# A change to a kernel

A Trainium2 kernel in raw Bass. Each change is traced through the code before it is run; then its result is given, and at the end why.

## The inputs

From the reference program:

~~~python
kernel_name = 'mk_flamingo_gated_d1_seqx_r4_4389c5'
~~~

The reference program's inputs, by name, type and shape:

~~~text
x: float32 [8, 256, 256]
ctx_1024: float32 [8, 256, 256]
mask_BxS2_bf1: bool [8, 256]
mask_BxSxS2_bf1: bool [8, 256, 256]
g_xattn: float32 [1]
g_ffn: float32 [1]
L0_xattn_Wq: float32 [256, 256]
L0_xattn_Wk: float32 [256, 256]
L0_xattn_Wv: float32 [256, 256]
L0_xattn_Wo: float32 [256, 256]
L0_xattn_bo: float32 [256]
L0_ffn_clip_x: float32 [1]
L0_ffn_clip_down: float32 [1]
L0_ffn_w_gate: float32 [704, 256]
L0_ffn_w_up: float32 [704, 256]
L0_ffn_w_down: float32 [256, 704]
~~~

## The kernel

This version passes the check below. Parts that the changes do not touch are left out, as marked.

~~~python
from contextlib import ExitStack
import concourse.bass as bass
from concourse import mybir
P = 128
ALU = mybir.AluOpType
ACT = mybir.ActivationFunctionType
AX = mybir.AxisListType
# ... lines 8 to 13 stand in the diff
EPS = 1e-5
class Chain:
    def __init__(self, engine, sem):
        self.engine, self.sem, self.base, self.n = engine, sem, 0, 0
    def then(self, instruction):
        instruction.then_inc(self.sem, 1)
        self.n += 1
        return self.base + self.n
    def wait(self):
        self.engine.wait_ge(self.sem, self.base + self.n)
    def step(self, instruction):
        self.then(instruction)
        self.wait()
    def loop(self, i, per_iteration):
        self.before = self.base + self.n
        self.per = per_iteration
        self.base, self.n = self.before + i * per_iteration, 0
    def end(self, iterations):
        assert self.n == self.per, (self.n, self.per)
        self.base, self.n = self.before + iterations * self.per, 0
def flamingo_block(nc, x, ctx_in, mask_rows, mask_full, g_xattn, g_ffn, Wq, Wk, Wv, Wo, bo,
                   clip_x, clip_down, w_gate, w_up, w_down, out):
    B, S, E = x.shape
    I = w_gate.shape[0]
    H = 16
    D = E // H
    EC = E // P
    QC = S // P
    NT = B * QC
    T = B * S
    IC = -(-I // P)
    ILAST = I - (IC - 1) * P
    GROUPS = H // 4
    TERM_GROUPS = ((0, 3, 0), (3, 2, 1), (5, 1, 2))
    HI, MID, LO = (0, 2), (1, 1), (2, 0)
    KR = 6 * D
    KM = KR + 2
# ... lines 51 to 56 left out
    DVE_AT = {("rec", 0): 12, ("div", 0): 13, ("rec", 1): 14, ("div", 1): 14, ("rec", 2): H, ("div", 2): H + 1,
              ("div", 3): H + 5, ("rec", 3): H + 4, "residual": H + 8, ("stats", 0): H + 10, ("stats", 1): H + 11,
# ... lines 59 to 62 left out
    assert E == 2 * P and S == 2 * P and D == 16 and CW == 512
    scratch = nc.dram_tensor("qk_parts", (B, 2, 3, E, S), BF16).ap()
# ... lines 65 to 67 left out
    with ExitStack() as stack:
# ... lines 69 to 72 left out
        def sem(name):
            return stack.enter_context(nc.semaphore(name))
        x_rows = sb("x_rows", [P, NT, E])
        w_t = sb("w_t", [P, 4, EC, E])
        v_all = sb("v_all", [P, NT, E])
# ... lines 78 to 80 left out
        wgu_rows = sb("wgu_rows", [P, 2, IC, E])
        wd_rows = sb("wd_rows", [P, EC, I])
        wgu_b = sb("wgu_b", [P, 2, IC, E], BF16)
        wd_b = sb("wd_b", [P, EC, I], BF16)
        wgu_t = sb("wgu_t", [P, 2, EC, IC * P], BF16)
        wd_t = sb("wd_t", [P, IC, E], BF16)
        ident_f = sb("ident_f", [P, P])
        ident_b = sb("ident_b", [P, P], BF16)
        ones_f = sb("ones_f", [P, P])
        tg_bo = sb("tg_bo", [P, E])
        wd_scale = sb("wd_scale", [P, E])
        wd_diag = sb("wd_diag", [P, EC, P])
# ... lines 93 to 125 left out
        k_st = big[:, words:2 * words].bitcast(BF16).rearrange("p (a h s) -> p a h s", a=2, h=H)
        ctx_rows = big[:, 2 * words:2 * words + 2 * QC * E].rearrange("p (a c e) -> p a c e", a=2, c=QC)
# ... lines 128 to 135 left out
        w_rows = part(4 * EC * E, True).rearrange("p (w c e) -> p w c e", w=4, c=EC)
        xn = part(2 * QC * E).rearrange("p (a c e) -> p a c e", a=2, c=QC)
# ... lines 138 to 142 left out
        att = part(2 * QC * E).rearrange("p (a c e) -> p a c e", a=2, c=QC)
        att_t = part(EC * S).rearrange("p (c s) -> p c s", c=EC)
        centred = part(QC * E).rearrange("p (c e) -> p c e", c=QC)
        xq = part(2 * CT * E, True).rearrange("p (a t e) -> p a t e", a=2, t=CT)
        xq_b = part(CT * E // 2).bitcast(BF16).rearrange("p (t e) -> p t e", t=CT)
# ... lines 148 to 155 left out
        bank_o = pb("bank_o", [P, 512])
        bank_m = pb("bank_m", [P, 512])
        spare = (bank_o, bank_m)
# ... lines 159 to 166 left out
        idents, consts, ones_rows = sem("idents"), sem("consts"), sem("ones_rows")
        w_tr, w_ready = sem("w_tr"), sem("w_ready")
# ... lines 169 to 179 left out
        w_scaled, w_rounded, w_whole = sem("w_scaled"), sem("w_rounded"), sem("w_whole")
        wq_tr, wq_ready = sem("wq_tr"), sem("wq_ready")
        diag_ready, diag_done, wd_scale_ready = sem("diag_ready"), sem("diag_done"), sem("wd_scale_ready")
        a_done, max_done = sem("a_done"), sem("max_done")
        mt_done, mf_done, mp_done = sem("mt_done"), sem("mf_done"), sem("mp_done")
        s_done, exp_done = sem("s_done"), sem("exp_done")
        v_ready = sem("v_ready")
        pv_done, ot_done = sem("pv_done"), sem("ot_done")
        ot_tr, nrm_done = sem("ot_tr"), sem("nrm_done")
        at_tr, at_done = sem("at_tr"), sem("at_done")
# ... lines 190 to 197 stand in the diff
        gate_done, up_done, silu_done, h_done = sem("gate_done"), sem("up_done"), sem("silu_done"), sem("h_done")
        pad_zero, h_scale_ready = sem("pad_zero"), sem("h_scale_ready")
        y_rounded, y_free, hq_ready = sem("y_rounded"), sem("y_free"), sem("hq_ready")
        down_done, y_scaled, out_ready = sem("down_done"), sem("y_scaled"), sem("out_ready")
        out_last = sem("out_last")
        dve_chain, pool_chain = sem("dve_chain"), sem("pool_chain")
        G, CLIP, TG, EXPC, SIG = (scal[:, n:n + 2] for n in (0, 2, 4, 6, 8))
        AMAX, S_X, INV_X, HMAX, S_H, INV_H, OUT_S, PSUM_, PALL, TMP, TMP2 = (scal[:, n:n + 1] for n in range(10, 21))
        block = stack.enter_context(nc.Block())
        def tiles(b):
            return slice(QC * b, QC * b + QC) if isinstance(b, int) else bass.ds(b * QC, QC)
        def tile(t):
            return slice(t, t + 1) if isinstance(t, int) else bass.ds(t, 1)
# ... lines 211 to 227 left out
        def pairs(engine, first, last, step):
            with engine.Fori(0, (last - first + 1) // 2) as i:
# ... lines 230 to 232 left out
        def _(sp):
# ... lines 234 to 257 left out
            for b in range(5, B):
                x_load(b)
            w_load(sp, 3, Wo)
            def stack_load(b, p, half):
# ... lines 262 to 264 left out
                for at, n, k in TERM_GROUPS:
                    sp.dma_start(q_st[at * D:(at + n) * D, p, h], parts_of[0][0:n * D, h]).then_inc(done, 16)
                    sp.dma_start(k_st[at * D:(at + n) * D, p, h], parts_of[1][k * D:(k + n) * D, h]
                                 ).then_inc(done, 16)
            def max_rows(b, p, half):
                sp.wait_ge(mp_done, 2 * b + half + 1)
                for k in range(2):
                    sp.dma_start(q_st[KR + k:KR + k + 1, p, HH * half:HH * half + HH],
                                 max_parts[:, half, k]).then_inc(max_in[half], 16)
            for b in range(B):
# ... lines 275 to 281 left out
                if b + 4 < B:
# ... lines 283 to 287 left out
            for p in range(2):
                sp.wait_ge(parts_out[p], 16 + 16 * B // 2)
            def step(b, p, i=None, ahead=True, after=True):
                max_rows(b, p, 1)
                if after:
                    sp.wait_ge(s_done, H * b + HH)
                    stack_load(b + 2, p, 0)
                if ahead:
                    max_rows(b + 1, 1 - p, 0)
                if after:
                    sp.wait_ge(s_done, H * b + H)
                    stack_load(b + 2, p, 1)
# ... lines 300 to 304 left out
            with sp.Fori(0, B - 1) as b:
                sp.wait_ge(out_ready, b + 1)
                sp.dma_start(out_dram[:, tiles(b)], x_rows[:, tiles(b)]).then_inc(stored, 16)
            sp.wait_ge(out_last, 1)
            sp.dma_start(out_dram[:, tiles(B - 1)], x_rows[:, tiles(B - 1)]).then_inc(stored, 16)
            sp.wait_ge(stored, 16 * B)
        @block.gpsimd
        def _(pool):
            chain = Chain(pool, pool_chain)
            pool.memset(ident_f[:], 0.0).then_inc(idents, 1)
            pool.memset(ident_b[:], 0.0).then_inc(idents, 1)
            pool.wait_ge(idents, 2)
# ... lines 317 to 322 stand in the diff
            pool.wait_ge(pad_zero, 1)
            def rstd(y, var, v, t, out):
                alone(pool)
                chain.step(pool.tensor_scalar(v, var, EPS, None, ALU.add))
                chain.step(pool.tensor_tensor(y, v, minus_half[:], ALU.pow))
                chain.step(pool.tensor_tensor(t, v, y, ALU.mult))
                chain.step(pool.tensor_tensor(v, t, y, ALU.mult))
                alone(pool)
                chain.step(pool.tensor_scalar(t, v, -0.5, 1.5, ALU.mult, ALU.add))
                alone(pool)
                return pool.tensor_tensor(out, y, t, ALU.mult)
            def project_rstd(b, p, i=None):
                pool.wait_ge(stats_done, b + 1)
                rstd(rs1[:, p], mv1[:, p, :, 1], newton[:, 0], newton[:, 1], rs1[:, p]).then_inc(rstd_done, 1)
            def lo_parts(b, p):
                for w in range(2):
                    pool.wait_ge(mid_done, 2 * b + w + 1)
                    pool.tensor_tensor(parts[:, p, w, LO[w]], resid[:, p, w], parts[:, p, w, MID[w]],
                                       ALU.subtract).then_inc(lo_done, 1)
            def project(b, p, i=None):
                project_rstd(b + 3, 1 - p)
                lo_parts(b, p)
# ... lines 345 to 353 stand in the diff
                project(i * 2 + 1, 1)
            chain.end(2)
            def v_copy(b, p):
                alone(pool)
                pool.tensor_copy(v_cur[:, p, :, :, 0:D],
                                 v_all[:, tiles(b)].rearrange("p c (h d) -> p c h d", h=H)).then_inc(v_ready, 1)
            def max_split(b, half):
                pool.wait_ge(mf_done, 2 * b + half + 1)
                alone(pool)
                chain.step(pool.tensor_copy(max_parts[:, half, 0], max_f[:, half]))
                pool.tensor_tensor(max_parts[:, half, 1], max_f[:, half], max_parts[:, half, 0],
                                   ALU.subtract).then_inc(mp_done, 1)
            def second_norm(b, centre=True):
                pool.wait_ge(means_done, b + 1)
                alone(pool)
                if centre:
                    pool.tensor_tensor(centred[:], x_rows[:, tiles(b)],
                                       mv2_now[:, :, 0:1].to_broadcast([P, QC, E]), ALU.subtract
# ... lines 372 to 374 left out
                rstd(newton[:, 2], mv2_now[:, :, 1], newton[:, 0], newton[:, 1], rs2[:, tiles(b)]).then_inc(rs2_ready, 1)
            def step(b, p, i=None, first=False, ahead=True):
                if not first:
                    pool.wait_ge(max_in[1], 32 * b)
                max_split(b, 1)
                pool.tensor_tensor(x_rows[:, tiles(b)], x_rows[:, tiles(b)],
                                   tg_bo[:].unsqueeze(1).to_broadcast([P, QC, E]), ALU.add
                                   ).then_inc(x_res_ready, 1)
                if ahead:
                    if not first:
                        pool.wait_ge(pv_done, GROUPS * b)
                    v_copy(b + 1, 1 - p)
                    pool.wait_ge(max_in[0], 32 * (b + 1))
                    max_split(b + 1, 0)
                if not first:
                    second_norm(b - 1)
            project(4, 0)
            lo_parts(5, 1)
# ... lines 393 to 398 stand in the diff
            pool.wait_ge(tg_ready, 1)
            step(0, 0, first=True)
            with pool.Fori(0, 3) as i:
                chain.loop(i, 16)
                step(i * 2 + 1, 1)
                step(i * 2 + 2, 0)
# ... lines 405 to 412 stand in the diff
                for t in tiles_of:
                    i = n * CT + t
                    done = pool.tensor_scalar(xq[:, n % 2, t], x_rows[:, i], mv2[:, i, 0:1], rs2[:, i:i + 1],
                                              ALU.subtract, ALU.mult)
                done.then_inc(pool_x, 1)
            pool.wait_ge(scale_ready, 1)
            pool.wait_ge(xq_ready, 1)
            over_scale(2, (0, 1))
            over_scale(2, (2, 3))
            for n in range(NCH):
                for m, c in enumerate(POOL_CHUNKS):
                    pool.wait_ge(silu_done, n * IC + c + 4)
                    pool.wait_ge(up_copied, 2 * n + m + 1)
                    pool.tensor_tensor(h_all[:, c, n * CW:(n + 1) * CW], up_scaled[:], silu[:, 1], ALU.mult
                                       ).then_inc(pool_h_done, 1)
# ... lines 428 to 433 stand in the diff
                                   ).then_inc(out_ready, 1)
        @block.scalar
        def _(act):
            ctx_load(act, 0)
            w_load(act, 1, Wk)
            w_load(act, 2, Wv)
            act.dma_start(mask_u8[:], mask_full.rearrange("b (c p) s -> p (b c) s", p=P)).then_inc(mask_in, 16)
            act.sem_inc(silu_done, 3)
            def weight_copy(n):
                act.wait_ge(w_tr, n + 1)
# ... lines 444 to 450 left out
                done.then_inc(w_ready, 1)
# ... lines 452 to 454 left out
            def project(b, p, j, ahead=True, pieces=(0, 0, 0)):
                for w, done in enumerate((q_done, k_done)):
                    act.wait_ge(done, b + 1)
                    if w == 0:
                        act.wait_ge(parts_out[p], 16 * j + 16)
                    act.activation(parts[:, p, w, HI[w]], bank_a[:, w], ACT.Copy).then_inc(hi_done, 1)
                    if w == 0:
                        round_weights(pieces[0], pieces[1])
                for w in range(2):
                    act.wait_ge(res_done, 2 * b + w + 3)
                    act.activation(parts[:, p, w, MID[w]], resid[:, p, w], ACT.Copy).then_inc(mid_done, 1)
                    if w == 0:
                        act.wait_ge(v_done, b + 1)
                        act.activation(v_all[:, tiles(b)], bank_o[:].rearrange("p (c e) -> p c e", c=QC), ACT.Copy
                                       ).then_inc(v_stored, 1)
                if ahead:
                    xt_copy(b + 2, p)
                round_weights(pieces[1], pieces[2])
# ... lines 473 to 478 left out
            def max_copy(b, half, start=False):
# ... lines 480 to 482 left out
                act.activation(max_f[:, half], bank_m[0:HH, 0:S], ACT.Copy).then_inc(mf_done, 1)
# ... lines 484 to 492 left out
            def mask_biases(b):
                act.wait_ge(mask_in, 16)
                t = bass.ds(b * (2 * QC), 2 * QC)
                act.activation(mask_bias[:, t], mask_u8[:, t], ACT.Identity, scale=MASKED, bias=minus_masked[:]
                               ).then_inc(mask_ready, 1)
            def project_and_mask(b, p, j):
                project(b, p, j)
# ... lines 500 to 505 left out
            project(4, 0, 2)
            act.wait_ge(ffn_w_in, 80)
            project(5, 1, 2, pieces=(0, 3, 5))
            max_copy(0, 0, True)
            project(6, 0, 3, ahead=False, pieces=(5, 8, 10))
            project(7, 1, 3, ahead=False, pieces=(10, 12, 14))
            def exp(b, h, start):
                act.wait_ge(s_done, H * b + h + 1)
                if not (start and h < HH):
                    act.wait_ge(pv_done, GROUPS * b + h // 4 - 1)
                act.activation(p_buf[:, h % HH], bank_a[:, h % 2].rearrange("p (c s) -> p c s", c=QC), ACT.Exp,
                               scale=SCALE).then_inc(exp_done, 1)
            def ot_copy(b, g, start=False):
                act.wait_ge(pv_done, GROUPS * b + g + 1)
                if not start:
                    act.wait_ge(ot_tr, GROUPS * b + g - 1)
                act.activation(o_t[:, g % 2], bank_o[:, 0:S], ACT.Copy).then_inc(ot_done, 1)
            def att_copy(b):
                act.wait_ge(at_tr, b + 1)
                act.activation(att_t[:], bank_m[:].rearrange("p (c s) -> p c s", c=EC), ACT.Copy
                               ).then_inc(at_done, 1)
            def ffn_weights(n):
# ... lines 528 to 535 left out
                elif n < 9:
                    c = 2 * (n - 6)
                    w = 2 if n < 8 else 1
                    act.activation(wd_t[:, c:c + w], bank[:, 0:w * E].rearrange("p (c e) -> p c e", c=w),
                                   ACT.Copy).then_inc(wq_ready, 1)
                else:
                    act.activation(wd_t[0:ILAST, IC - 1], bank[0:ILAST, 0:E], ACT.Copy).then_inc(wq_ready, 1)
# ... lines 543 to 551 left out
            def step(b, p, i=None, first=False, ahead=True):
                for h in range(H):
                    exp(b, h, first)
                    for what, of, _ in at_head(ACT_AT, h, b, p, first, ahead):
                        other(what, of, first)
                    if not ahead and h >= HH:
                        ffn_weights(h - HH)
# ... lines 559 to 567 left out
            act.wait_ge(scale_ready, 1)
            def xq_copy(n):
                act.wait_ge(xq_tr, n + 1)
                act.activation(xq_t[:, :, bass.ds(n * CW, CW)],
                               bank_m[:].bitcast(BF16).rearrange("p (k t) -> p k t", k=EC), ACT.Copy
# ... lines 573 to 592 left out
            with act.Fori(0, NCH - 1) as n:
# ... lines 594 to 596 left out
            with act.Fori(0, NCH) as n:
                for q in range(CT):
                    t = n * CT + q
                    act.wait_ge(y_free, t + 1)
                    act.activation(h_round[:, q], h_all[:, :, bass.ds(t * P, P)], ACT.Identity,
                                   scale=INV_H, bias=magic[:]).then_inc(y_rounded, 1)
        @block.vector
        def _(dve):
# ... lines 605 to 608 left out
            dve.memset(ones_f[:], 1.0).then_inc(consts, 1)
            for s, n in ((res_done, 2), (v_stored, 1), (h_done, 2), (pool_h_done, 1), (y_free, CT), (y_scaled, 4)):
                dve.sem_inc(s, n)
            def stats(b, p, j):
                dve.wait_ge(x_in[p], j * 16 + 16)
                alone(dve)
                for c in range(QC):
                    chain.then(dve.bn_stats(stats1[:, p, c], x_rows[:, tile(b * QC + c)]))
                chain.wait()
                alone(dve)
                for c in range(QC):
                    done = dve.bn_aggr(mv1[:, p, c], stats1[:, p, c])
                done.then_inc(stats_done, 1)
# ... lines 622 to 627 left out
            def ctx_copy(b, p):
                dve.wait_ge(ct_done, b + 1)
                dve.tensor_copy(ctx_t[:, p], bank_b[:, 2 + p]).then_inc(ctx_t_ready, 1)
            def maxima(b, p, h, bank):
                dve.wait_ge(a_done, H * b + h + 1)
                dve.tensor_reduce(neg_max[:, p, :, h], bank.rearrange("p (c s) -> p c s", c=QC),
                                  axis=AX.X, op=ALU.max, negate=True).then_inc(max_done, 1)
            def project(b, p, j, xs=True, st=True, heads=None):
                if xs:
                    normalise(b + 2, p)
                if st:
                    stats(b + 3, 1 - p, j + 1 + p)
                for w in range(2):
                    dve.wait_ge(hi_done, 2 * b + w + 1)
                    dve.tensor_tensor(resid[:, p, w], bank_a[:, w], parts[:, p, w, HI[w]], ALU.subtract
                                      ).then_inc(res_done, 1)
                    if heads:
                        maxima(0, 0, heads[w], bank_m[:])
                if heads:
                    maxima(0, 0, heads[2], bank_m[:])
                if xs:
                    ctx_copy(b + 2, p)
                if heads:
                    maxima(0, 0, heads[3], bank_m[:])
            def mask_sums(n):
                dve.wait_ge(mask_in, 16)
                t = bass.ds(n * (NT // 4), NT // 4)
                chain.then(dve.tensor_reduce(mask_sum[:, t], mask_u8[:, t], axis=AX.X, op=ALU.add))
            def weight_amax(g):
                dve.wait_ge(ffn_w_in, 80)
                chain.then(dve.tensor_reduce(w_amax[:, bass.ds(g * IC, IC - 1)], wgu_rows[:, tile(g), 0:IC - 1].squeeze(1),
                                             axis=AX.X, op=ALU.max, apply_absolute_value=True))
                chain.then(dve.tensor_reduce(w_amax[0:ILAST, bass.ds(g * IC + (IC - 1), 1)],
                                             wgu_rows[0:ILAST, tile(g), IC - 1].squeeze(1),
                                             axis=AX.X, op=ALU.max, apply_absolute_value=True))
# ... lines 663 to 672 stand in the diff
                chain.loop(i, 8)
                project(i * 2, 0, i)
                mask_sums(i * 2)
                project(i * 2 + 1, 1, i)
                mask_sums(i * 2 + 1)
                weight_amax(i)
            chain.end(2)
            dve.wait_ge(pad_in, 16)
            dve.tensor_copy(pad_f[:], pad_u8[:]).then_inc(pad_ready, 1)
            chain.wait()
            dve.tensor_reduce(mask_all[:], mask_sum[:], axis=AX.X, op=ALU.min).then_inc(all_ready, 1)
            project(4, 0, 2, heads=range(0, 4))
            chain.step(dve.tensor_reduce(w_amax[:, 2 * IC:], wd_rows[:], axis=AX.X, op=ALU.max, apply_absolute_value=True))
            chain.step(dve.tensor_scalar(w_scale[:], w_amax[:], 1.0 / QMAX, None, ALU.mult))
            dve.reciprocal(w_inv[:], w_scale[:]).then_inc(w_scaled, 1)
            project(5, 1, 2, st=False, heads=range(4, 8))
            dve.wait_ge(tanhs, 2)
            dve.tensor_scalar(tg_bo[:], tg_bo[:], TG[:, 0:1], None, ALU.mult).then_inc(tg_ready, 1)
            chain.step(dve.tensor_scalar(EXPC, EXPC, 1.0, None, ALU.add))
            chain.then(dve.reciprocal(SIG, EXPC))
            dve.wait_ge(full_counted, 1)
            chain.step(dve.tensor_tensor(poison[:], mask_sum[:], bank_o[:, 0:NT], ALU.min))
            chain.step(dve.reciprocal(poison[:], poison[:]))
            chain.step(dve.tensor_scalar(poison[:], poison[:], 0.0, None, ALU.mult))
            dve.tensor_reduce(PSUM_, poison[:], axis=AX.X, op=ALU.add).then_inc(poison_sum, 1)
            dve.tensor_scalar(gate_x[:], poison[:], TG[:, 0:1], None, ALU.add).then_inc(gate_ready, 1)
            dve.tensor_copy(full_rows[:], bank_o[:, NT:NT + 1]).then_inc(full_ready, 1)
            project(6, 0, 3, xs=False, st=False, heads=range(8, 12))
            project(7, 1, 3, xs=False, st=False, heads=range(12, 16))
            rows = bank_m[:, 0:QC * P].rearrange("p (c h x) -> p c h x", c=QC, h=4)
            def reciprocals(b, g):
                dve.wait_ge(ot_tr, GROUPS * b + g + 1)
                chain.then(dve.reciprocal(rec[:, g % 2], rows[:, :, :, D]))
            def divide(b, p, g):
                chain.wait()
                dve.tensor_tensor(att[:, p, :, 4 * D * g:4 * D * (g + 1)].rearrange("p c (h d) -> p c h d", h=4),
                                  rows[:, :, :, 0:D],
                                  rec[:, g % 2].unsqueeze(3).to_broadcast([P, QC, 4, D]), ALU.mult
                                  ).then_inc(nrm_done, 1)
            def residual(b):
                dve.wait_ge(x_res_ready, b + 1)
                dve.wait_ge(wo_done, b + 1)
                for c in range(QC):
                    t = tile(b * QC + c)
                    done = dve.scalar_tensor_tensor(x_rows[:, t].squeeze(1), bank_m[:, c * E:(c + 1) * E],
                                                    gate_x[:, t], x_rows[:, t].squeeze(1), ALU.mult, ALU.add)
# ... lines 719 to 723 left out
            def row_means(b):
                chain.wait()
                dve.wait_ge(rs2_ready, b + 1)
# ... lines 727 to 730 left out
            def row_maxima(b):
                if isinstance(b, int) and b == B - 1:
                    dve.wait_ge(means_done, B)
# ... lines 734 to 738 left out
                dve.tensor_reduce(row_max[:, tiles(b)], centred[:], axis=AX.X, op=ALU.max, apply_absolute_value=True
                                  ).then_inc(row_done, 1)
            def whole_weights(u):
                ranges = ((wgu_b[:, :, 0:IC - 1], wgu_rows[:, :, 0:IC - 1]),
                          (wgu_b[0:ILAST, :, IC - 1], wgu_rows[0:ILAST, :, IC - 1]), (wd_b[:], wd_rows[:]))
                if u == 0:
                    dve.wait_ge(w_rounded, 2 * IC + EC)
                    for whole, rounded in ranges:
                        chain.then(dve.tensor_scalar(whole, rounded, -MAGIC, None, ALU.add))
# ... lines 748 to 752 left out
                if u == 3:
                    for c in range(EC):
                        done = dve.tensor_scalar(wd_diag[:, c], ident_f[:], w_scale[:, 2 * IC + c:2 * IC + c + 1],
                                                 None, ALU.mult)
                    done.then_inc(diag_ready, 1)
            def other(what, b, p):
# ... lines 759 to 764 left out
                elif what[0] == "stats":
# ... lines 766 to 770 left out
            def step(b, p, first=False, ahead=True):
                for h in range(H):
                    for what, of, q in at_head(DVE_AT, h, b, p, first):
                        other(what, of, q)
                    if ahead:
                        maxima(b + 1, 1 - p, h, bank_b[:, h % 4])
                    elif h % 2:
                        whole_weights(h // 2)
            step(0, 0, first=True)
            with dve.Fori(0, 3) as i:
                chain.loop(i, 12)
                step(i * 2 + 1, 1)
                step(i * 2 + 2, 0)
            chain.end(3)
# ... lines 785 to 803 stand in the diff
            def quantise(n, a):
                dve.wait_ge(xq_tr, n)
                if isinstance(n, int):
                    dve.wait_ge(x_over_scale, 1)
                else:
                    dve.wait_ge(pool_x, n * 2 - 2)
                chain.then(dve.tensor_scalar(xq_b[:], xq[:, tile(a)].squeeze(1), MAGIC, MAGIC, ALU.add, ALU.subtract))
            def clip():
                chain.wait()
                dve.tensor_scalar(xq_b[:], xq_b[:], QMAX, -QMAX - 1, ALU.min, ALU.max).then_inc(xq_ready, 1)
            for t in range(CT):
# ... lines 815 to 817 left out
            chain.then(dve.tensor_scalar(xq_b[:], xq[:, 0], MAGIC, MAGIC, ALU.add, ALU.subtract))
# ... lines 819 to 824 left out
            def h_maximum(n, c):
# ... lines 826 to 830 left out
                chain.then(dve.tensor_reduce(h_max[0:r, tile(u)], h_all[0:r, c, bass.ds(n * CW, CW)], axis=AX.X, op=ALU.max,
                                             apply_absolute_value=True))
            def products(n, ahead=False):
                for c, maxima_of in zip(DVE_CHUNKS, ((), (0,), (2, 1), (3,))):
# ... lines 835 to 837 left out
                    dve.scalar_tensor_tensor(h_all[0:r, c, bass.ds(n * CW, CW)], up_banks[c % 3][0:r],
# ... lines 839 to 842 left out
                    if ahead and c == 3:
                        quantise(n + 2, n)
                    if ahead and c == IC - 1:
                        clip()
                h_maximum(n, IC - 1)
                h_maximum(n, 4)
            with dve.Fori(0, 2) as n:
                chain.loop(n, IC + 1)
                products(n, ahead=True)
            chain.end(2)
            products(2)
# ... lines 854 to 861 stand in the diff
            chain.then(dve.tensor_scalar(wd_scale[:], wd_scale[:], OUT_S, None, ALU.mult))
            def whole(b):
                def round_tile(i):
                    dve.wait_ge(y_rounded, i + 1)
                    dve.tensor_scalar(hq[:, :, i * P:(i + 1) * P], h_round[:, i % CT], -MAGIC, None, ALU.add
                                      ).then_inc(y_free, 1)
                def clip_tile(i):
                    t = slice(i * P, (i + 1) * P)
                    dve.wait_ge(y_free, i + CT + 1)
                    dve.tensor_scalar(hq[:, :, t], hq[:, :, t], QMAX, -QMAX - 1, ALU.min, ALU.max
                                      ).then_inc(hq_ready, 1)
# ... lines 873 to 880 left out
            def scale_down(b):
# ... lines 882 to 884 left out
                dve.tensor_tensor(v_all[:, tiles(b)], bank_b[:, b % 4].rearrange("p (c e) -> p c e", c=QC),
                                  wd_scale[:].unsqueeze(1).to_broadcast([P, QC, E]), ALU.mult
                                  ).then_inc(y_scaled, 1)
            for b in range(B):
# ... lines 889 to 891 left out
            scale_down(B - 2)
            scale_down(B - 1)
            dve.wait_ge(y_scaled, B + 4)
            dve.tensor_tensor(x_rows[:, tiles(B - 1)], x_rows[:, tiles(B - 1)], v_all[:, tiles(B - 1)], ALU.add
                              ).then_inc(out_last, 1)
        @block.tensor
        def _(pe):
            mm, tr = nc.tensor.matmul, nc.tensor.transpose
            pe.wait_ge(idents, 4)
            def weight_tr(n):
                pe.wait_ge(w_in[n], 16)
                for k in range(EC):
                    for f in range(EC):
                        done = tr(spare[n % 2][:, k * E + f * P:k * E + (f + 1) * P],
                                  w_rows[:, n, f, k * P:(k + 1) * P], ident_f[:])
                done.then_inc(w_tr, 1)
            def x_tr(b, p, j):
                pe.wait_ge(xn_ready, b + 1)
                for k in range(EC):
                    for c in range(QC):
                        done = tr(bank_b[:, p, k * S + c * P:k * S + (c + 1) * P],
                                  xn[:, p, c, k * P:(k + 1) * P], ident_f[:])
                done.then_inc(xt_done, 1)
                pe.wait_ge(c_in[p], 16 * j + 16)
                for k in range(EC):
                    for c in range(QC):
                        done = tr(bank_b[:, 2 + p, k * S + c * P:k * S + (c + 1) * P],
                                  ctx_rows[:, p, c, k * P:(k + 1) * P], ident_f[:])
                done.then_inc(ct_done, 1)
            def max_tr(b, p, half, used):
                pe.wait_ge(*used)
                pe.wait_ge(max_done, H * b + HH * (half + 1))
                for c in range(QC):
                    done = tr(bank_m[0:HH, c * P:(c + 1) * P], neg_max[:, p, c, HH * half:HH * (half + 1)],
                              ident_f[:])
                done.then_inc(mt_done, 1)
                return mf_done, 2 * b + half + 1
            def early_scores(h):
# ... lines 930 to 935 left out
                else:
                    pe.wait_ge(w_ready, 4)
                    pe.wait_ge(mask_ready, B // 2)
                for c in range(QC):
                    to = bank_m[:, c * S:(c + 1) * S]
                    mm(to, q_st[0:KR, 0, h, c * P:(c + 1) * P], k_st[0:KR, 0, h], start=True, stop=False)
                    done = mm(to, ident_b[:], mask_bias[:, c], start=False, stop=True)
                done.then_inc(a_done, 1)
            def project(b, p, j, ahead=True, heads=None):
                for w, (src, ready, done) in enumerate(((xn_t, xn_t_ready, q_done), (ctx_t, ctx_t_ready, k_done))):
                    pe.wait_ge(ready, b + 1)
                    pe.wait_ge(res_done, 2 * b + w + 1)
                    for f in range(EC):
                        for k in range(EC):
                            last = mm(bank_a[:, w, f * S:(f + 1) * S], w_t[:, w, k, f * P:(f + 1) * P],
                                      src[:, p, k * S:(k + 1) * S], start=(k == 0), stop=(k == EC - 1))
# ... lines 952 to 957 stand in the diff
                    pe.wait_ge(full_ready, 1)
                for c in range(QC):
                    for k in range(EC):
                        last = mm(bank_o[:, c * E:(c + 1) * E], ctx_t[:, p, k * S + c * P:k * S + (c + 1) * P],
                                  w_t[:, 2, k], start=(k == 0), stop=(k == EC - 1))
                last.then_inc(v_done, 1)
                if heads:
                    early_scores(heads[2])
                if ahead:
                    x_tr(b + 2, p, j + 1)
                if heads:
                    early_scores(heads[3])
            weight_tr(0)
            weight_tr(1)
# ... lines 972 to 982 stand in the diff
            pe.wait_ge(pad_ready, 1)
            pe.wait_ge(all_ready, 1)
            pe.wait_ge(v_stored, 7)
            tr(bank_o[:, 0:NT], pad_f[:], ident_f[0:NT, 0:NT])
            mm(bank_o[:, NT:NT + 1], ones_f[:], mask_all[:], start=True, stop=True).then_inc(full_counted, 1)
            used = max_tr(0, 0, 0, (w_ready, 4))
            project(6, 0, 3, ahead=False, heads=range(8, 12))
            project(7, 1, 3, ahead=False, heads=range(12, 16))
            pe.wait_ge(ones_rows, 1)
            def ffn_weights(n):
                if n == 0:
                    pe.wait_ge(w_whole, 1)
                    pe.wait_ge(max_done, B * H)
# ... lines 996 to 998 left out
                if n < 6:
                    g = n // 3
                    for k in range(EC):
                        for a in range(2):
                            c = 2 * (n % 3) + a
                            r = P if c < IC - 1 else ILAST
                            done = tr(bank[:, (2 * k + a) * P:(2 * k + a) * P + r],
                                      wgu_b[0:r, g, c, k * P:(k + 1) * P], ident_b[0:r, 0:r])
                else:
                    cs = ((0, 1), (2, 3), (4,), (5,))[n - 6]
                    for a, c in enumerate(cs):
                        r = P if c < IC - 1 else ILAST
                        for f in range(EC):
                            done = tr(bank[0:r, a * E + f * P:a * E + (f + 1) * P],
                                      wd_b[:, f, c * P:c * P + r], ident_b[:])
                done.then_inc(wq_tr, 1)
            def attend(masked):
                def scores_for_max(b, p, j, h):
# ... lines 1017 to 1019 left out
                    for c in range(QC):
                        to = bank_b[:, h % 4, c * S:(c + 1) * S]
                        done = mm(to, q_st[0:KR, p, h, c * P:(c + 1) * P], k_st[0:KR, p, h], start=True,
                                  stop=not masked)
                        if masked:
                            done = mm(to, ident_b[:], mask_bias[:, tile(b * QC + c)].squeeze(1), start=False, stop=True)
                    done.then_inc(a_done, 1)
                def scores_for_exp(b, p, h, start=False):
# ... lines 1028 to 1031 left out
                    for k in range(QC):
                        to = bank_a[:, h % 2, k * S:(k + 1) * S]
                        done = mm(to, k_st[0:KM, p, h, k * P:(k + 1) * P], q_st[0:KM, p, h], start=True,
                                  stop=not masked)
                        for c in range(QC if masked else 0):
                            done = mm(to[:, c * P:(c + 1) * P],
# ... lines 1038 to 1040 left out
                def product_with_v(b, p, g, start=False):
# ... lines 1042 to 1044 left out
                    if not start:
                        pe.wait_ge(ot_done, GROUPS * b + g)
                    for k in range(QC):
                        for n in range(4):
                            h = 4 * g + n
                            done = mm(bank_o[n * 2 * D:(n + 1) * 2 * D, 0:S], v_cur[:, p, k, h],
                                      p_buf[:, h % HH, k], start=(k == 0), stop=(k == QC - 1))
                    done.then_inc(pv_done, 1)
                def back_tr(b, g, used):
                    pe.wait_ge(*used)
                    pe.wait_ge(ot_done, GROUPS * b + g + 1)
                    for c in range(QC):
                        done = tr(bank_m[:, c * P:(c + 1) * P], o_t[:, g % 2, c * P:(c + 1) * P], ident_f[:])
                    done.then_inc(ot_tr, 1)
                    return nrm_done, GROUPS * b + g + 1
                def att_tr(b, p, used):
                    pe.wait_ge(*used)
                    for f in range(EC):
                        for c in range(QC):
                            done = tr(bank_m[:, f * S + c * P:f * S + (c + 1) * P],
                                      att[:, p, c, f * P:(f + 1) * P], ident_f[:])
                    done.then_inc(at_tr, 1)
                    return at_done, b + 1
                def project_out(b, used):
                    pe.wait_ge(*used)
                    pe.wait_ge(at_done, b + 1)
                    for c in range(QC):
                        for f in range(EC):
                            done = mm(bank_m[:, c * E:(c + 1) * E], att_t[:, f, c * P:(c + 1) * P], w_t[:, 3, f],
# ... lines 1074 to 1089 left out
                def step(b, p, j, used, first=False, ahead=True):
                    for h in range(H):
                        scores_for_exp(b, p, h, first)
                        if ahead:
                            scores_for_max(b + 1, 1 - p, j + p, h)
                        for what, of, q in at_head(PE_AT, h, b, p, first, ahead):
                            used = other(what, of, q, used, first)
                        if not ahead and h >= H // 2:
                            ffn_weights(h - H // 2)
                    return used
                def last_used(b):
                    at, what = max((at, what) for what, at in PE_AT.items() if what[0] == "back" and at < H)
                    return nrm_done, GROUPS * (b - 1) + what[1] + 1
                pe.wait_ge(res_done, 2 * B + 2)
                pe.wait_ge(v_stored, B + 1)
                used = step(0, 0, 0, (mf_done, 1), first=True)
                with pe.Fori(0, 3) as i:
# ... lines 1107 to 1110 left out
                for what in leftover(PE_AT):
                    used = other(what, 7, 1, used)
                    if what == ("back", 3):
                        ffn_weights(8)
                        ffn_weights(9)
                return used
            pe.wait_ge(full_ready, 1)
            full = pe.value_load(full_rows[0:1, 0:1], min_val=0, max_val=P * S)
            with pe.If(full == P * S):
                used = attend(False)
# ... lines 1121 to 1135 stand in the diff
                bank = bank_m[:].bitcast(BF16)
                for k in range(EC):
                    for t in range(CT):
                        done = tr(bank[:, k * CW + t * P:k * CW + (t + 1) * P], xq_b[:, t, k * P:(k + 1) * P],
                                  ident_b[:])
                done.then_inc(xq_tr, 1)
            xq_transpose(0)
            up_banks = (bank_b[:, 3], bank_a[:, 0], bank_a[:, 1])
            def gate_up(n, ahead=True):
                pe.wait_ge(xq_t_ready, n + 1)
                for c in range(IC):
                    r, u = (P if c < IC - 1 else ILAST), n * IC + c
                    for g, (to, free, done) in enumerate((
                            (bank_b[0:r, c % 3], (silu_done, u + 1), gate_done),
                            (up_banks[c % 3][0:r], product_free(n, c), up_done))):
                        pe.wait_ge(*free)
                        alone(pe)
                        for k in range(EC):
                            last = mm(to, wgu_t[:, g, k, c * P:c * P + r], xq_t[:, k, bass.ds(n * CW, CW)],
                                      start=(k == 0), stop=(k == EC - 1))
                        last.then_inc(done, 1)
                    if ahead and c == 2:
                        xq_transpose(n + 1)
# ... lines 1159 to 1166 stand in the diff
                    pe.wait_ge(y_scaled, b + 1)
                    for c in range(QC):
                        pe.wait_ge(hq_ready, b * QC + c + 1)
                        for f in range(IC):
                            last = mm(bank_b[:, 2 * p + q, c * E:(c + 1) * E],
                                      hq[:, f, bass.ds(b * S + c * P, P)], wd_t[:, f],
                                      start=(f == 0), stop=(f == IC - 1))
                    last.then_inc(down_done, 1)
            pe.wait_ge(pad_zero, 2)
            pairs(pe, 0, 3, down)
# ... lines 1177 to 1197 left out
~~~

## The check

Each version is built for the chip and then run in the instruction-level simulator with its race detector on. The run must end, and the outputs must be finite and agree with the reference within bounds. A version can fail by a data race, a semaphore race, a deadlock, NaN or inf, wrong values, a read of memory that it has not written, or a refusal by the build. The simulator fills memory that was never written with NaN and refuses most reads of bytes that still belong to an earlier tile.

## Change 1, to the kernel above

~~~diff
--- before.py
+++ after.py
@@ -8,6 +8,8 @@
 F32 = mybir.dt.float32
 BF16 = mybir.dt.bfloat16
 U8 = mybir.dt.uint8
+RMAX = bass.bass_isa.ReduceOp.max
+RADD = bass.bass_isa.ReduceOp.add
 MAGIC = 12582912.0
 QMAX = 127.0
 MASKED = 1e30
@@ -190,8 +192,8 @@
         wo_done, x_res_ready, x2_done = sem("wo_done"), sem("x_res_ready"), sem("x2_done")
         means_done, centre_done = sem("means_done"), sem("centre_done")
         row_done = sem("row_done")
-        rs2_ready, amax_part, amax_spread, scale_ready = (
-            sem("rs2_ready"), sem("amax_part"), sem("amax_spread"), sem("scale_ready"))
+        rs2_ready, amax_part, amax_all, scale_ready = (
+            sem("rs2_ready"), sem("amax_part"), sem("amax_all"), sem("scale_ready"))
         poison_sum, x_over_scale = sem("poison_sum"), sem("x_over_scale")
         xq_ready, xq_tr, xq_t_ready = sem("xq_ready"), sem("xq_tr"), sem("xq_t_ready")
         pool_h_done, up_copied, pool_x = sem("pool_h_done"), sem("up_copied"), sem("pool_x")
@@ -317,6 +319,10 @@
             for m in (ident_f, ident_b):
                 pool.affine_select(out=m[:], in_=m[:], compare_op=ALU.not_equal, fill=1.0, base=0,
                                    pattern=[[-1, P]], channel_multiplier=1).then_inc(idents, 1)
+            pool.wait_ge(idents, 4)
+            pool.memset(k_st[KR:KM].rearrange("r a h s -> r (a h s)").bitcast(mybir.dt.uint32), 0x3F803F80
+                        ).then_inc(ones_rows, 1)
+            pool.wait_ge(ones_rows, 1)
             chain.step(pool.memset(minus_half[:], -0.5))
             pool.sem_inc(rs2_ready, 1)
             pool.memset(wd_t[ILAST:P, IC - 1], 0.0).then_inc(pad_zero, 1)
@@ -345,9 +351,6 @@
             for b in range(3):
                 project_rstd(b, b % 2)
             pool.wait_ge(rstd_done, 3)
-            pool.memset(k_st[KR:KM].rearrange("r a h s -> r (a h s)").bitcast(mybir.dt.uint32), 0x3F803F80
-                        ).then_inc(ones_rows, 1)
-            pool.wait_ge(ones_rows, 1)
             with pool.Fori(0, 2) as i:
                 chain.loop(i, 10)
                 project(i * 2, 0)
@@ -393,6 +396,8 @@
             max_split(0, 0)
             lo_parts(6, 0)
             lo_parts(7, 1)
+            pool.wait_ge(poison_sum, 1)
+            pool.partition_all_reduce(PALL, PSUM_, P, RADD).then_inc(amax_all, 1)
             pool.wait_ge(v_stored, B + 1)
             pool.wait_ge(consts, 1)
             v_copy(0, 0)
@@ -405,8 +410,9 @@
             chain.end(3)
             step(7, 1, ahead=False)
             second_norm(B - 1, centre=False)
-            pool.wait_ge(rs2_ready, B + 1)
-            pool.wait_ge(pv_done, GROUPS * B)
+            pool.wait_ge(amax_part, 1)
+            pool.partition_all_reduce(AMAX, TMP, P, RMAX).then_inc(amax_all, 1)
+            pool.wait_ge(amax_all, 2)
             pool.memset(h_all[ILAST:P, IC - 1], 0.0).then_inc(pad_zero, 1)
             pool.wait_ge(pad_zero, 2)
             def over_scale(n, tiles_of):
@@ -428,6 +434,8 @@
                     if n == 0:
                         pool.wait_ge(xq_ready, 2)
                         over_scale(3, (2 * m, 2 * m + 1))
+            pool.wait_ge(amax_part, 2)
+            pool.partition_all_reduce(HMAX, TMP2, P, RMAX).then_inc(amax_all, 1)
             with pool.Fori(0, B - 1) as b:
                 pool.wait_ge(y_scaled, b + 5)
                 pool.tensor_tensor(x_rows[:, tiles(b)], x_rows[:, tiles(b)], v_all[:, tiles(b)], ALU.add
@@ -663,10 +671,10 @@
             chain.step(dve.memset(w_amax[:], 1.0))
             chain.then(dve.memset(h_max[:], 0.0))
             stats(0, 0, 0)
+            stats(1, 1, 0)
             normalise(0, 0)
-            stats(1, 1, 0)
+            ctx_copy(0, 0)
             normalise(1, 1)
-            ctx_copy(0, 0)
             stats(2, 0, 1)
             ctx_copy(1, 1)
             with dve.Fori(0, 2) as i:
@@ -785,19 +793,18 @@
             step(7, 1, ahead=False)
             for what in leftover(DVE_AT):
                 other(what, 7, 1)
-            dve.wait_ge(diag_done, 1)
-            chain.step(dve.tensor_reduce(PALL, bank_o[:, E:E + P], axis=AX.X, op=ALU.add))
+            dve.wait_ge(amax_all, 1)
             chain.then(dve.tensor_tensor(SIG[:, 0:1], SIG[:, 0:1], PALL, ALU.add))
-            dve.tensor_copy(wd_scale[:], bank_o[:, 0:E]).then_inc(wd_scale_ready, 1)
             dve.wait_ge(rs2_ready, B + 1)
             dve.wait_ge(row_done, B)
             chain.step(dve.tensor_tensor(row_max[:], row_max[:], rs2[:], ALU.mult))
             dve.tensor_reduce(TMP, row_max[:], axis=AX.X, op=ALU.max).then_inc(amax_part, 1)
+            dve.wait_ge(diag_done, 1)
+            dve.tensor_copy(wd_scale[:], bank_o[:, 0:E]).then_inc(wd_scale_ready, 1)
             def quant_scale(amax, sigmoid, scale, inverse):
                 chain.step(dve.tensor_scalar(scale, amax, sigmoid, 1.0 / QMAX, ALU.mult, ALU.mult))
                 chain.step(dve.reciprocal(inverse, scale))
-            dve.wait_ge(amax_spread, 1)
-            chain.step(dve.tensor_reduce(AMAX, bank_m[:, 0:P], axis=AX.X, op=ALU.max))
+            dve.wait_ge(amax_all, 2)
             quant_scale(AMAX, SIG[:, 0:1], S_X, INV_X)
             chain.step(dve.tensor_scalar(rs2[:], rs2[:], INV_X, None, ALU.mult))
             dve.scalar_tensor_tensor(x_shift[:], mv2[:, :, 0], -1.0, rs2[:], ALU.mult, ALU.mult).then_inc(scale_ready, 1)
@@ -854,8 +861,7 @@
             products(3)
             chain.wait()
             dve.tensor_reduce(TMP2, h_max[:], axis=AX.X, op=ALU.max).then_inc(amax_part, 1)
-            dve.wait_ge(amax_spread, 2)
-            chain.step(dve.tensor_reduce(HMAX, bank_m[:, 0:P], axis=AX.X, op=ALU.max))
+            dve.wait_ge(amax_all, 3)
             chain.step(dve.tensor_scalar(S_H, HMAX, SIG[:, 1:2], 1.0 / QMAX, ALU.mult, ALU.mult))
             dve.reciprocal(INV_H, S_H).then_inc(h_scale_ready, 1)
             chain.step(dve.tensor_scalar(OUT_S, S_H, TG[:, 1:2], None, ALU.mult))
@@ -952,6 +958,9 @@
                     last.then_inc(done, 1)
                     if heads:
                         early_scores(heads[w])
+                if isinstance(b, int) and b == 0:
+                    x_tr(1, 1, 0)
+                    pe.wait_ge(w_ready, 3)
                 pe.wait_ge(v_stored, b + 1)
                 if heads and b == 6:
                     pe.wait_ge(gate_ready, 1)
@@ -972,11 +981,9 @@
             x_tr(0, 0, 0)
             pe.wait_ge(w_ready, 1)
             weight_tr(2)
-            x_tr(1, 1, 0)
-            pe.wait_ge(w_ready, 3)
-            with pe.Fori(0, 2) as i:
-                project(i * 2, 0, i)
-                project(i * 2 + 1, 1, i)
+            pe.wait_ge(w_ready, 2)
+            for b in range(4):
+                project(b, b % 2, b // 2)
             weight_tr(3)
             project(4, 0, 2, heads=range(0, 4))
             project(5, 1, 2, heads=range(4, 8))
@@ -1121,15 +1128,10 @@
             with pe.Else():
                 attend(True)
             pe.wait_ge(*used)
-            def spread(to, column):
-                return tr(to, column.to_broadcast([P, P]), ident_f[:])
             pe.wait_ge(diag_ready, 1)
-            pe.wait_ge(poison_sum, 1)
-            mm(bank_o[:, 0:E], ones_f[:], wd_diag[:].rearrange("p c e -> p (c e)"), start=True, stop=True)
-            spread(bank_o[:, E:E + P], PSUM_).then_inc(diag_done, 1)
+            mm(bank_o[:, 0:E], ones_f[:], wd_diag[:].rearrange("p c e -> p (c e)"), start=True, stop=True
+               ).then_inc(diag_done, 1)
             pe.wait_ge(wq_ready, 10)
-            pe.wait_ge(amax_part, 1)
-            spread(bank_m[:, 0:P], TMP).then_inc(amax_spread, 1)
             pe.wait_ge(wd_scale_ready, 1)
             def xq_transpose(n):
                 pe.wait_ge(xq_ready, n + 1)
@@ -1159,8 +1161,6 @@
             with pe.Fori(0, NCH - 1) as n:
                 gate_up(n)
             gate_up(NCH - 1, ahead=False)
-            pe.wait_ge(amax_part, 2)
-            spread(bank_m[:, 0:P], TMP2).then_inc(amax_spread, 1)
             def down(n, p, i=None):
                 for q in range(2):
                     b = n * 2 + q
~~~

### Trace

1. Hunks in order.
- RMAX and RADD are defined.
- `amax_spread` becomes `amax_all`.
- The ones memset of `k_st[KR:KM]` (inc `ones_rows`) moves to the head of the Pool stream.
- Pool gains three `partition_all_reduce` calls: PSUM_→PALL, TMP→AMAX, TMP2→HMAX, each with an inc of `amax_all`.
- Pool loses `rs2_ready, B + 1` and `pv_done, GROUPS * B` before the `h_all` pad memset.
- DVE startup order becomes stats 0, stats 1, normalise 0, ctx_copy 0, normalise 1.
- DVE loses its reduces from bank_o and bank_m; the `wd_scale` copy moves after the TMP reduce.
- PE defers `x_tr(1, 1, 0)` into project(0) and unrolls projects 0 to 3.
- PE loses the `spread` transposes and their waits.

2. Ones memset. KR = 96 and KM = 98, so it covers partitions 96 and 97. Does anything else own those bytes early? `stack_load` writes rows (at..at+n)*D, ending at (5+1)*16 = 96, so it misses row 96. `ctx_rows` starts at word 2*words, past k_st. The definition of `part` is left out. `w_rows`, with Wo transposed only after project(3), and `xn`, used through the projections, both outlive even the old memset position. An overlap would therefore have damaged the old version as well. PE still has `pe.wait_ge(ones_rows, 1)`, and Pool waits `idents` 4, reached by 2 memsets and 2 selects. Nothing fails here.

3. DVE startup and Pool. stats(0) and stats(1) use slots 0 and 1 of `stats1` and `mv1`. stats_done can now reach 2 before rstd_done is 1, so rstd(1) may start right behind rstd(0). Is scratch overwritten too soon? The last op of rstd(0) reads rs1[0] and newton[1]. rstd(1) first writes newton[0], waits, writes rs1[1], waits, and only then writes newton[1]. That is a write after an older read on the same engine. The Trainium skill's GPSIMD reference says each core starts N+1 after finishing its share of N, and each core serves its own 16 partitions, so no cross-core access arises; what orders the pair is the waits in rstd(1) before it writes newton[1]. The body of normalise is left out, but its inputs are still produced first.

4. PE startup by hand. weight_tr 0, 1 and 2 use bank_o, bank_m and bank_o; `w_ready, 1` stands before weight_tr(2). x_tr(0) raises xt_done to 1 and ct_done to 1. Then `w_ready, 2` permits w_t 0 and 1. project(0) q waits xn_t_ready 1 and res_done 1 (preset to 2). k waits ctx_t_ready 1 and res_done 2. Can ctx_t_ready 1 arrive? DVE runs ctx_copy(0) before normalise(1), needing only ct_done 1, which x_tr(0) gave. Under the old DVE order it also would not wait on x_tr(1).

5. x_tr(1) waits xn_ready 2, from normalise(1), which needs rstd_done 2 from stats(1), already issued. It writes bank_b 1 and 3, unused so far. ctx_copy(1) then sees ct_done 2. If ACT copies xt(1) before its project(0), does a cycle form? PE reaches x_tr(1) without any ACT project result, because res_done was preset to 2. ACT startup lines are left out; weight copies 0 to 2 need only the three weight transposes, all issued earlier. Next `w_ready, 3` frees bank_o from weight 2 and supplies w_t[2] before the V matmul. No cycle is visible.

6. Unrolled trips: b = 0..3 give p = 0,1,0,1 and j = 0,0,1,1, the values of the old loop. x_tr(b+2, p, j+1): b = 0 waits c_in[0] ≥ 32 for batch 2; b = 3 waits c_in[1] ≥ 48 for batch 5. The new branch fires only at b = 0. x_tr(2) rewrites bank_b 0 and 2 after xn_t_ready 1 and ctx_t_ready 1 were waited. Batches 1 to 3 keep the original transposition sequence.

7. First all-reduce. It stands after lo_parts(7,1), which depends on ACT project 7. DVE raises poison_sum before its project(6), so the wait is met; DVE's poison work needs full_counted from PE, not this Pool point. PSUM_ and PALL are [P,1] columns of `scal`, and bank_o was the old PSUM carrier; the names do not put them in PSUM. GPSIMD is thus legal, and cross-partition reduction is its job by the GPSIMD reference. RADD of 128 partials replaces transpose plus free-axis add: the same sum up to rounding.

8. Second all-reduce. Pool waits amax_part 1. DVE reaches that after rs2_ready B+1 and row_done B. Pool supplies rs2_ready in `second_norm(B - 1, centre=False)`, ahead of the wait, so there is no cycle. DVE waits amax_all 1 before the SIG add and 2 before quant_scale. Could increment 2 satisfy the wait for 1? Reduce 2 is gated by amax_part 1, issued after DVE passed amax_all 1, so the increments are distinguishable.

9. The removed pv_done wait. `h_all` may share bytes with p_buf or v_cur. Is PE finished when the pad memset runs? Pool waits amax_all 2, which follows amax_part 1, which follows row_done 8 and DVE's residual(7). That residual waited wo_done 8, a PE matmul after the last attention products and back transposes. PE completes matmuls in program order by the TensorE page, so pv_done 32 is implied, and `rs2_ready` was waited by DVE. The old two waits are both covered transitively.

10. DVE scale section. `chain.then` on SIG is followed by `chain.step` on row_max, whose wait includes SIG before quant_scale reads it. TMP is published by amax_part. The wd_scale copy waits diag_done 1; PE issues that after diag_ready, independent of amax. PE then waits wd_scale_ready before xq_transpose(0), so xq_tr later carries the visibility of wd_scale to DVE's in-place multiply. PE does not need amax for diag_done, so moving the copy closes no loop.

11. bank_m without spread. xq_transpose(0) waits xq_ready 1, which lies after residual(7) and after AMAX on DVE, so bank_m readers have finished; ffn weight copies are closed by wq_ready 10. At the end, `down` waits hq_ready before writing bank_b; hq_ready follows y_rounded on ACT and h_scale_ready after the products, covering gate and up readers.

12. Third all-reduce. Pool has issued all its products before waiting amax_part 2; DVE's h_max depends on those products, not on later Pool work. HMAX is read after amax_all 3, TMP2 is not reused in the printed lines, and the Pool residual loop starts afterwards on y_scaled. Counts 1, 2, 3 match the three increments.

13. Forecast: the riskiest new access is PE's project(0) ahead of x_tr(1), closed by DVE's `ctx_copy(0, 0)` ahead of `normalise(1, 1)` together with `pe.wait_ge(w_ready, 3)` before V. The pad memset is closed by `amax_all, 2`. Residual doubt rests on left-out ACT startup lines and the aliasing map. The version should pass.

Verdict before the run: it passes the check (chance of passing: 84 in 100).

### Result

The version passed the check. It also gave the right result on a Trainium2 chip.

## Why change 1 passed

A near version failed with a data race:

~~~text
RaceCondition: Serialization hazard (Pool instruction with Q7 core 6 writing SBUF partitions 96-111 then Pool instruction with Q7 core 0 writing SBUF partitions 96-111): the earlier instruction is Pool instruction #9 and engine Pool is only synchronized with Pool instructions through #6 when the current instruction issues; two Q7 cores both reading, or both writing, the same 16 SBUF partitions at the same time can corrupt data and hang the Pool engine (seen on trn2 hardware). Make the Pool engine wait for the earlier instruction's completion before it issues the current one.
Earlier instruction:
[cut]
~~~

From that version to this one:

~~~diff
--- before.py
+++ after.py
@@ -320,6 +320,8 @@
                 pool.affine_select(out=m[:], in_=m[:], compare_op=ALU.not_equal, fill=1.0, base=0,
                                    pattern=[[-1, P]], channel_multiplier=1).then_inc(idents, 1)
+            pool.wait_ge(idents, 4)
             pool.memset(k_st[KR:KM].rearrange("r a h s -> r (a h s)").bitcast(mybir.dt.uint32), 0x3F803F80
                         ).then_inc(ones_rows, 1)
+            pool.wait_ge(ones_rows, 1)
             chain.step(pool.memset(minus_half[:], -0.5))
             pool.sem_inc(rs2_ready, 1)
@@ -350,5 +352,4 @@
                 project_rstd(b, b % 2)
             pool.wait_ge(rstd_done, 3)
-            pool.wait_ge(ones_rows, 1)
             with pool.Fori(0, 2) as i:
                 chain.loop(i, 10)
~~~

The risky place is the early Pool memset of `k_st[KR:KM]`. KR = 6·16 = 96 and KM = 98, so the operand starts at partition 96. Q7 cores are counted from the operand's start, so core 0 writes there. The two `affine_select` instructions on `ident_f` and `ident_b` span 128 partitions from 0, so core 6 writes 96-111. These are different bytes, but two cores are on the same 16 partitions. The message states that both writing at the same time can corrupt data and hang Pool.

`pool.wait_ge(idents, 4)` keeps it right: two memsets and two selects give 4, so both selects have completed. The near version lacked that line. Its message names core 6, then core 0, on 96-111; #9 is likely a select and the later one the ones memset.

The near version also waited `ones_rows` only before the Fori. Here that wait follows the memset directly and orders it before the memset of `minus_half`, whose shape is not printed. A hazard on that second pair was not reported; not run separately. Before the change, the memset stood behind `pool.wait_ge(rstd_done, 3)`, with its own `ones_rows` wait directly after it.

The trace in hindsight. The deciding place was step 2, which recounted partitions 96 and 97 and cited `idents` 4 from two memsets and two selects. It asked only who else owns those bytes and never which core writes them. It named no use for `pool.wait_ge(ones_rows, 1)` on Pool. Step 3 looked at cores only for rstd. Step 13 named PE's project(0) order as the riskiest access, so the core hazard was never closed by reason. Steps 2, 3, 5, 11 and 13 lean on left-out lines: `part`, normalise, ACT startup, the quantise start and the aliasing map. The pass settles those doubts for the simulator, and the chip gave the right result.

To carry over. When a Pool instruction whose operand starts at a nonzero partition is moved, map its Q7 cores from that start and check that completion waits or an explicit drain separate it from Pool neighbours covering the same 16 partitions with another core, both reading or both writing, even on different bytes.
